# A change to a kernel

A Trainium2 kernel in Tile for eight cores. Each change is traced through the code before it is run; then its result is given, and at the end why.

## The inputs

From the reference program:

~~~python
kernel_name = 'mk_seq_preln_d1_jaxref_r8_57d99f'
~~~

The reference program's inputs, by name, type and shape, before any split over the cores:

~~~text
L0_attn_x: bfloat16 [16, 512, 128]
L0_attn_wq_w: bfloat16 [128, 128]
L0_attn_wq_b: bfloat16 [128]
L0_attn_wk_w: bfloat16 [128, 128]
L0_attn_wk_b: bfloat16 [128]
L0_attn_wv_w: bfloat16 [128, 128]
L0_attn_wv_b: bfloat16 [128]
L0_attn_wo_w: bfloat16 [128, 128]
L0_attn_wo_b: bfloat16 [128]
L0_ffn_w_gate: bfloat16 [352, 128]
L0_ffn_w_up: bfloat16 [352, 128]
L0_ffn_w_down: bfloat16 [128, 352]
~~~

## The kernel

This version passes the check below.

~~~python
import concourse.tile as tile
import concourse.bass as bass
from concourse import mybir
from concourse.kernels.custom_comms.mesh import tile_mesh_allgather_device
F32, F16, BF16, U16 = mybir.dt.float32, mybir.dt.float16, mybir.dt.bfloat16, mybir.dt.uint16
A = mybir.AluOpType
AF = mybir.ActivationFunctionType
AX = mybir.AxisListType
CORES = ("core_a", "core_b", "hbm")
ONE_DOWN = 1.0 - 2.0**-12
def input_shard_spec():
    return {"L0_attn_x": (CORES, None, None)}
def kernel(tc, ins, outs):
    nc = tc.nc
    x_in = ins["L0_attn_x"]
    out = outs[0]
    V, S, G, T = nc.vector, nc.scalar, nc.gpsimd, nc.tensor
    from contextlib import ExitStack
    ctx = ExitStack()
    with ctx:
        cst = ctx.enter_context(tc.sbuf_pool(name="cst", bufs=1))
        wk = ctx.enter_context(tc.sbuf_pool(name="wk", bufs=4))
        psA = ctx.enter_context(tc.psum_pool(name="psA", bufs=4))
        psC = ctx.enter_context(tc.psum_pool(name="psC", bufs=4))
        def pm(shape, dt, name):
            return psC.tile(shape, dt, name=name, tag="m")
        x_sb = cst.tile([128, 2, 4, 128], BF16, name="x_sb")
        for b in range(2):
            nc.sync.dma_start(out=x_sb[:, b], in_=x_in[b].rearrange("(p t) f -> p t f", t=4))
        w_sb = {}
        for i, n in enumerate(("wq", "wk", "wv", "wo")):
            w_sb[n] = cst.tile([128, 128], BF16, name=n + "_sb")
            (nc.scalar if i % 2 else nc.gpsimd).dma_start(out=w_sb[n][:], in_=ins[f"L0_attn_{n}_w"][:, :])
        bq = cst.tile([64, 2], BF16, name="bq")
        bk = cst.tile([64, 2], BF16, name="bk")
        bo = cst.tile([128, 1], BF16, name="bo")
        bv = cst.tile([1, 128], BF16, name="bv")
        with nc.allow_non_contiguous_dma(reason="small bias"):
            nc.gpsimd.dma_start(out=bq[:], in_=ins["L0_attn_wq_b"][:].rearrange("(h d) -> d h", h=2))
            nc.gpsimd.dma_start(out=bk[:], in_=ins["L0_attn_wk_b"][:].rearrange("(h d) -> d h", h=2))
            nc.gpsimd.dma_start(out=bo[:], in_=ins["L0_attn_wo_b"][:].rearrange("(d o) -> d o", o=1))
            nc.gpsimd.dma_start(out=bv[:], in_=ins["L0_attn_wv_b"][:].rearrange("(o d) -> o d", o=1))
        wgu = cst.tile([128, 6, 128], BF16, name="wgu")
        V.memset(wgu[96:128, 2, :], 0.0)
        V.memset(wgu[96:128, 5, :], 0.0)
        for j, n in enumerate(("w_gate", "w_up")):
            w = ins[f"L0_ffn_{n}"]
            nc.scalar.dma_start(out=wgu[:, 3 * j:3 * j + 2, :], in_=w[0:256, :].rearrange("(t p) f -> p t f", p=128))
            nc.scalar.dma_start(out=wgu[0:96, 3 * j + 2, :], in_=w[256:352, :])
        wd = cst.tile([128, 352], BF16, name="wd")
        nc.scalar.dma_start(out=wd[:], in_=ins["L0_ffn_w_down"][:, :])
        idb = cst.tile([128, 128], BF16, name="idb")
        idh = cst.tile([128, 128], F16, name="idh")
        cen = cst.tile([128, 128], BF16, name="cen")
        ones = cst.tile([1, 128], BF16, name="ones")
        mhalf = cst.tile([128, 8], F32, name="mhalf")
        G.memset(idb[:], 0.0)
        G.affine_select(out=idb[:], in_=idb[:], compare_op=A.not_equal, fill=1.0, base=0, pattern=[[-1, 128]], channel_multiplier=1)
        G.memset(cen[:], -1.0 / 128)
        G.affine_select(out=cen[:], in_=cen[:], compare_op=A.not_equal, fill=127.0 / 128, base=0, pattern=[[-1, 128]], channel_multiplier=1)
        V.tensor_copy(out=idh[:], in_=idb[:])
        V.memset(ones[:], 1.0)
        V.memset(mhalf[:], -0.5)
        bqs = cst.tile([64, 2], F32, name="bqs")
        bkf = cst.tile([64, 2], F32, name="bkf")
        V.tensor_scalar(out=bqs[:], in0=bq[:], scalar1=0.125, scalar2=None, op0=A.mult)
        V.tensor_copy(out=bkf[:], in_=bk[:])
        bob = cst.tile([128, 128], BF16, name="bob")
        V.tensor_copy(out=bob[:], in_=bo[:].broadcast_to([128, 128]))
        xn = cst.tile([128, 2, 4, 128], F16, name="xn")
        st = cst.tile([128, 8, 6], F32, name="st")
        mv = cst.tile([128, 8, 2], F32, name="mv")
        rs1 = cst.tile([128, 8], F32, name="rs1")
        for b in range(2):
            for t in range(4):
                i = b * 4 + t
                V.bn_stats(out=st[:, i, :], in_=x_sb[:, b, t, :])
                V.bn_aggr(out=mv[:, i, :], in_=st[:, i, :])
            sl = slice(b * 4, b * 4 + 4)
            V.tensor_scalar(out=rs1[:, sl], in0=mv[:, sl, 1], scalar1=1e-5, scalar2=None, op0=A.add)
            G.tensor_tensor(out=rs1[:, sl], in0=rs1[:, sl], in1=mhalf[:, sl], op=A.pow)
            for t in range(4):
                i = b * 4 + t
                V.tensor_scalar(out=xn[:, b, t, :], in0=x_sb[:, b, t, :], scalar1=mv[:, i, 0:1], scalar2=rs1[:, i:i + 1],
                                op0=A.subtract, op1=A.mult)
        wT = {}
        for n in ("wq", "wk", "wv", "wo"):
            p = pm([128, 128], BF16, "p_wt")
            T.transpose(p[:], w_sb[n][:], idb[:])
            wT[n] = cst.tile([128, 128], BF16, name=n + "T")
            S.copy(out=wT[n][:], in_=p[:])
        pwoc = pm([128, 128], F32, "p_woc")
        T.matmul(pwoc[:], lhsT=w_sb["wo"][:], rhs=cen[:], start=True, stop=True)
        woh = cst.tile([128, 128], F16, name="woh")
        wol = cst.tile([128, 128], F16, name="wol")
        V.tensor_copy(out=woh[:], in_=pwoc[:])
        V.tensor_tensor(out=wol[:], in0=pwoc[:], in1=woh[:], op=A.subtract)
        xT = cst.tile([128, 2, 512], BF16, name="xT")
        xnT = cst.tile([128, 2, 512], F16, name="xnT")
        for b in range(2):
            p = pm([128, 4, 128], BF16, "p_xT")
            for t in range(4):
                T.transpose(p[:, t, :], x_sb[:, b, t, :], idb[:])
            S.copy(out=xT[:, b, :], in_=p[:].rearrange("p t f -> p (t f)"))
        qT = cst.tile([65, 2, 2, 512], F16, name="qT")
        kT = cst.tile([65, 2, 2, 512], F16, name="kT")
        va = cst.tile([128, 2, 4, 2, 65], F16, name="va")
        V.memset(kT[64:65], 1.0)
        G.memset(va[:], 1.0)
        for b in range(2):
            p = pm([128, 4, 128], F16, "p_xnT")
            for t in range(4):
                T.transpose(p[:, t, :], xn[:, b, t, :], idh[:])
            V.tensor_copy(out=xnT[:, b, :], in_=p[:].rearrange("p t f -> p (t f)"))
            for h in range(2):
                hs = slice(h * 64, h * 64 + 64)
                pq = pm([64, 512], F32, "p_q")
                T.matmul(pq[:], lhsT=wT["wq"][:, hs], rhs=xnT[:, b, :], start=True, stop=True)
                S.activation(out=qT[0:64, b, h, :], in_=pq[:], func=AF.Identity, scale=0.125, bias=bqs[:, h:h + 1])
                pk = pm([64, 512], F32, "p_k")
                T.matmul(pk[:], lhsT=wT["wk"][:, hs], rhs=xnT[:, b, :], start=True, stop=True)
                S.activation(out=kT[0:64, b, h, :], in_=pk[:], func=AF.Identity, bias=bkf[:, h:h + 1])
            pv = pm([128, 4, 2, 64], F32, "p_v")
            for t in range(4):
                o = pv[:, t].rearrange("p h d -> p (h d)")
                T.matmul(o, lhsT=xnT[:, b, t * 128:(t + 1) * 128], rhs=wT["wv"][:], start=True, stop=False)
                T.matmul(o, lhsT=ones[:], rhs=bv[:], start=False, stop=True)
            S.copy(out=va[:, b, :, :, 0:64], in_=pv[:])
        on = cst.tile([128, 2, 4, 128], F16, name="on")
        last_exp = None
        for b in range(2):
            for h in range(2):
                mc = wk.tile([128, 4], F16, name="mc")
                for t in range(4):
                    pl = psA.tile([128, 512], F32, name="pl", tag="L")
                    T.matmul(pl[:], lhsT=qT[0:64, b, h, t * 128:(t + 1) * 128], rhs=kT[0:64, b, h, :], start=True, stop=True)
                    V.tensor_reduce(out=mc[:, t:t + 1], in_=pl[:], axis=AX.X, op=A.max, negate=True)
                pr = pm([128, 512], F32, "p_mr")
                for t in range(4):
                    T.matmul(pr[64:65, t * 128:(t + 1) * 128], lhsT=mc[:, t:t + 1], rhs=idh[:], start=True, stop=True)
                V.tensor_copy(out=qT[64:65, b, h, :], in_=pr[64:65, :])
                ex = wk.tile([128, 4, 512], F16, name="ex")
                for t in range(4):
                    pe = psA.tile([128, 512], F32, name="pe", tag="L")
                    T.matmul(pe[:], lhsT=kT[:, b, h, t * 128:(t + 1) * 128], rhs=qT[:, b, h, :], start=True, stop=True)
                    last_exp = S.activation(out=ex[:, t, :], in_=pe[:], func=AF.Exp)
                po = pm([128, 4, 65], F32, "p_o")
                for t in range(4):
                    for j in range(4):
                        T.matmul(po[:, t, :], lhsT=ex[:, j, t * 128:(t + 1) * 128], rhs=va[:, b, j, h, :], start=(j == 0), stop=(j == 3))
                ri = wk.tile([128, 4, 1], F32, name="ri")
                V.reciprocal(out=ri[:], in_=po[:, :, 64:65])
                V.tensor_tensor(out=on[:, b, :, h * 64:h * 64 + 64], in0=po[:, :, 0:64], in1=ri[:].broadcast_to([128, 4, 64]), op=A.mult)
        def fp4_round(xnv, n, nb, s_b, dst, tag, eng):
            E = wk.tile([128, n], BF16, name="E" + tag)
            S.activation(out=E[:], in_=xnv, func=AF.Abs, scale=512.0)
            V.tensor_scalar(out=E[:], in0=E[:], scalar1=640.0, scalar2=None, op0=A.max)
            t = wk.tile([128, n], F16, name="t" + tag)
            V.tensor_tensor(out=t[:], in0=xnv, in1=E[:], op=A.add)
            q = wk.tile([128, n], BF16, name="q" + tag)
            V.tensor_tensor(out=q[:], in0=t[:], in1=E[:], op=A.subtract)
            eng.tensor_tensor(out=dst, in0=q[:].rearrange("p (b k) -> p b k", k=16), in1=s_b, op=A.mult)
        def quant_w(src, n, tag, dst):
            nb = n // 16
            v = src.rearrange("p (b k) -> p b k", k=16)
            am = wk.tile([128, nb, 1], F32, name="am" + tag)
            V.tensor_reduce(out=am[:, :, 0], in_=v, axis=AX.X, op=A.max, apply_absolute_value=True)
            s = wk.tile([128, nb, 1], F32, name="s" + tag)
            V.tensor_scalar(out=s[:], in0=am[:], scalar1=1.0 / 6, scalar2=1e-12, op0=A.mult, op1=A.max)
            iv = wk.tile([128, nb, 1], F32, name="iv" + tag)
            V.reciprocal(out=iv[:], in_=s[:])
            xv = wk.tile([128, n], F32, name="xv" + tag)
            V.scalar_tensor_tensor(out=xv[:].rearrange("p (b k) -> p b k", k=16), in0=v, scalar=ONE_DOWN,
                                   in1=iv[:].broadcast_to([128, nb, 16]), op0=A.mult, op1=A.mult)
            fp4_round(xv[:], n, nb, s[:].broadcast_to([128, nb, 16]), dst.rearrange("p (b k) -> p b k", k=16), tag, G)
        wguq = cst.tile([128, 6, 128], F16, name="wguq")
        quant_w(wgu[:].rearrange("p t f -> p (t f)"), 768, "gu", wguq[:].rearrange("p t f -> p (t f)"))
        wdq = cst.tile([128, 384], BF16, name="wdq")
        G.memset(wdq[:, 352:384], 0.0)
        quant_w(wd[:], 352, "wd", wdq[:, 0:352])
        wguT = cst.tile([128, 768], F16, name="wguT")
        for j in range(2):
            p = pm([128, 3, 128], F16, "p_wgu")
            for t in range(3):
                T.transpose(p[:, t, :], wguq[:, 3 * j + t, :], idh[:])
            S.copy(out=wguT[:, j * 384:(j + 1) * 384], in_=p[:].rearrange("p t f -> p (t f)"))
        wdT = cst.tile([128, 3, 128], BF16, name="wdT")
        p = pm([128, 3, 128], BF16, "p_wd")
        for t in range(3):
            T.transpose(p[:, t, :], wdq[:, t * 128:(t + 1) * 128], idb[:])
        S.copy(out=wdT[:], in_=p[:])
        onT = cst.tile([128, 2, 512], F16, name="onT")
        xqT = cst.tile([128, 2, 512], F16, name="xqT")
        hq = cst.tile([128, 8, 384], BF16, name="hq")
        G.memset(hq[:, :, 352:384], 0.0)
        y = cst.tile([128, 2, 4, 128], BF16, name="y")
        NOSYNC = mybir.DependencyInfo(mybir.DependencyClass.NoSync, mybir.DependencyReason.DATA)
        for b in range(2):
            p = pm([128, 4, 128], F16, "p_onT")
            for t in range(4):
                T.transpose(p[:, t, :], on[:, b, t, :], idh[:])
            S.copy(out=onT[:, b, :], in_=p[:].rearrange("p t f -> p (t f)"))
            px = pm([128, 4, 128], F32, "p_x1")
            for t in range(4):
                ts_ = slice(t * 128, (t + 1) * 128)
                T.matmul(px[:, t, :], lhsT=xT[:, b, ts_], rhs=cen[:], start=True, stop=False)
                T.matmul(px[:, t, :], lhsT=bob[:], rhs=cen[:], start=False, stop=False)
                T.matmul(px[:, t, :], lhsT=onT[:, b, ts_], rhs=wol[:], start=False, stop=False)
                T.matmul(px[:, t, :], lhsT=onT[:, b, ts_], rhs=woh[:], start=False, stop=True)
            ss = wk.tile([128, 4], F32, name="ss")
            junk = wk.tile([128, 128], F16, name="junk")
            for t in range(4):
                S.activation(out=junk[:], in_=px[:, t, :], func=AF.Square, accum_out=ss[:, t:t + 1])
            va2 = wk.tile([128, 4], F32, name="va2")
            G.tensor_scalar(out=va2[:], in0=ss[:], scalar1=1.0 / 128, scalar2=1e-5, op0=A.mult, op1=A.add)
            rs2 = wk.tile([128, 4], F32, name="rs2")
            G.tensor_tensor(out=rs2[:], in0=va2[:], in1=mhalf[:, 0:4], op=A.pow)
            sd = wk.tile([128, 4, 1], F32, name="sd")
            V.scalar_tensor_tensor(out=sd[:, :, 0], in0=va2[:], scalar=1e-12, in1=rs2[:], op0=A.mult, op1=A.mult)
            am = wk.tile([128, 4, 8], F32, name="amx")
            V.tensor_reduce(out=am[:], in_=px[:].rearrange("p t (b k) -> p t b k", k=16), axis=AX.X, op=A.max, apply_absolute_value=True)
            s = wk.tile([128, 4, 8], F32, name="sx")
            V.scalar_tensor_tensor(out=s[:], in0=am[:], scalar=1.0 / 6, in1=sd[:].broadcast_to([128, 4, 8]), op0=A.mult, op1=A.max)
            iv = wk.tile([128, 32, 1], F32, name="ivx")
            s32 = s[:].rearrange("p t (b o) -> p (t b) o", o=1)
            V.reciprocal(out=iv[:], in_=s32)
            xv = wk.tile([128, 512], F32, name="xvx")
            V.scalar_tensor_tensor(out=xv[:].rearrange("p (b k) -> p b k", k=16), in0=px[:].rearrange("p t (b k) -> p (t b) k", k=16),
                                   scalar=1.0, in1=iv[:].broadcast_to([128, 32, 16]), op0=A.mult, op1=A.mult)
            xq = wk.tile([128, 4, 128], F16, name="xq")
            fp4_round(xv[:], 512, 32, s32.broadcast_to([128, 32, 16]), xq[:].rearrange("p t (b k) -> p (t b) k", k=16), "x", G)
            p = pm([128, 4, 128], F16, "p_xqT")
            for t in range(4):
                T.transpose(p[:, t, :], xq[:, t, :], idh[:])
            S.copy(out=xqT[:, b, :], in_=p[:].rearrange("p t f -> p (t f)"))
            for tp in range(2):
                hh = wk.tile([128, 704], F32, name="hh")
                for u in range(2):
                    t = 2 * tp + u
                    lt = xqT[:, b, t * 128:(t + 1) * 128]
                    pg = psA.tile([128, 352], F32, name="pg", tag="L")
                    T.matmul(pg[:], lhsT=lt, rhs=wguT[:, 0:352], start=True, stop=True)
                    pu = psA.tile([128, 352], F32, name="pu", tag="L")
                    T.matmul(pu[:], lhsT=lt, rhs=wguT[:, 384:736], start=True, stop=True)
                    sg = wk.tile([128, 352], F32, name="sg")
                    si = S.activation(out=sg[:], in_=pg[:], func=AF.Silu, scale=rs2[:, t:t + 1])
                    tc.add_manual_dep(si.ins, last_exp.ins.name, NOSYNC, reason="exp before silu")
                    V.scalar_tensor_tensor(out=hh[:, u * 352:(u + 1) * 352], in0=pu[:], scalar=rs2[:, t:t + 1], in1=sg[:], op0=A.mult, op1=A.mult)
                am = wk.tile([128, 44, 1], F32, name="amh")
                hv = hh[:].rearrange("p (b k) -> p b k", k=16)
                V.tensor_reduce(out=am[:, :, 0], in_=hv, axis=AX.X, op=A.max, apply_absolute_value=True)
                s = wk.tile([128, 44, 1], F32, name="sh")
                V.tensor_scalar(out=s[:], in0=am[:], scalar1=1.0 / 6, scalar2=1e-12, op0=A.mult, op1=A.max)
                iv = wk.tile([128, 44, 1], F32, name="ivh")
                V.reciprocal(out=iv[:], in_=s[:])
                xv = wk.tile([128, 704], F32, name="xvh")
                V.scalar_tensor_tensor(out=xv[:].rearrange("p (b k) -> p b k", k=16), in0=hv, scalar=1.0,
                                       in1=iv[:].broadcast_to([128, 44, 16]), op0=A.mult, op1=A.mult)
                E = wk.tile([128, 704], BF16, name="Eh")
                S.activation(out=E[:], in_=xv[:], func=AF.Abs, scale=512.0)
                V.tensor_scalar(out=E[:], in0=E[:], scalar1=640.0, scalar2=None, op0=A.max)
                tt = wk.tile([128, 704], F16, name="th")
                V.tensor_tensor(out=tt[:], in0=xv[:], in1=E[:], op=A.add)
                q = wk.tile([128, 704], BF16, name="qh")
                V.tensor_tensor(out=q[:], in0=tt[:], in1=E[:], op=A.subtract)
                i0 = b * 4 + 2 * tp
                for u in range(2):
                    G.tensor_tensor(out=hq[:, i0 + u, 0:352].rearrange("p (b k) -> p b k", k=16),
                                    in0=q[:, u * 352:(u + 1) * 352].rearrange("p (b k) -> p b k", k=16),
                                    in1=s[:, u * 22:(u + 1) * 22, :].broadcast_to([128, 22, 16]), op=A.mult)
                    ph = pm([128, 3, 128], BF16, "p_hT")
                    for c in range(3):
                        T.transpose(ph[:, c, :], hq[:, i0 + u, c * 128:(c + 1) * 128], idb[:])
                    hT = wk.tile([128, 3, 128], BF16, name="hT")
                    S.copy(out=hT[:], in_=ph[:])
                    t = 2 * tp + u
                    py = pm([128, 128], F32, "p_y")
                    T.matmul(py[:], lhsT=idb[:], rhs=x_sb[:, b, t, :], start=True, stop=False)
                    T.matmul(py[:], lhsT=bob[:], rhs=idb[:], start=False, stop=False)
                    T.matmul(py[:], lhsT=onT[:, b, t * 128:(t + 1) * 128], rhs=wT["wo"][:], start=False, stop=False)
                    for c in range(3):
                        T.matmul(py[:], lhsT=hT[:, c, :], rhs=wdT[:, c, :], start=False, stop=(c == 2))
                    S.copy(out=y[:, b, t, :], in_=py[:])
        ya = cst.tile([128, 8, 1024], BF16, name="ya")
        tile_mesh_allgather_device(tc, ya[:], y[:].rearrange("p b t f -> p (b t f)"), "R p f -> S p R f", replica_groups=[list(range(8))])
        for r in range(8):
            eng = nc.sync if r % 2 else nc.scalar
            eng.dma_start(out=out[2 * r:2 * r + 2].rearrange("b (p t) f -> p b (t f)", t=4),
                          in_=ya[:, r, :].rearrange("p (b f) -> p b f", b=2))
~~~

## The check

Each version is built for the chip and then run in the instruction-level simulator with its race detector on. The run must end, and the outputs must be finite and agree with the reference within bounds. A version can fail by a data race, a semaphore race, a deadlock, NaN or inf, wrong values, a read of memory that it has not written, or a refusal by the build. The simulator fills memory that was never written with NaN and refuses most reads of bytes that still belong to an earlier tile. Tile gives a tile its slot at its first write; tiles of one tag take their slots in the order in which the code first writes them, while other ready work may be reordered; a deadlock over slots is found when the kernel is built.

## Change 1, to the kernel above

~~~diff
--- before.py
+++ after.py
@@ -1,15 +1,19 @@
 import concourse.tile as tile
 import concourse.bass as bass
 from concourse import mybir
-from concourse.kernels.custom_comms.mesh import tile_mesh_allgather_device
-F32, F16, BF16, U16 = mybir.dt.float32, mybir.dt.float16, mybir.dt.bfloat16, mybir.dt.uint16
+F32, F16, BF16 = mybir.dt.float32, mybir.dt.float16, mybir.dt.bfloat16
 A = mybir.AluOpType
 AF = mybir.ActivationFunctionType
 AX = mybir.AxisListType
 CORES = ("core_a", "core_b", "hbm")
 ONE_DOWN = 1.0 - 2.0**-12
 def input_shard_spec():
-    return {"L0_attn_x": (CORES, None, None)}
+    return {
+        "L0_attn_x": (CORES, None, None),
+        "L0_ffn_w_gate": (CORES, None),
+        "L0_ffn_w_up": (CORES, None),
+        "L0_ffn_w_down": (("core_a", "core_b"), "hbm"),
+    }
 def kernel(tc, ins, outs):
     nc = tc.nc
     x_in = ins["L0_attn_x"]
@@ -19,59 +23,65 @@
     ctx = ExitStack()
     with ctx:
         cst = ctx.enter_context(tc.sbuf_pool(name="cst", bufs=1))
-        wk = ctx.enter_context(tc.sbuf_pool(name="wk", bufs=4))
-        psA = ctx.enter_context(tc.psum_pool(name="psA", bufs=4))
-        psC = ctx.enter_context(tc.psum_pool(name="psC", bufs=4))
-        def pm(shape, dt, name):
-            return psC.tile(shape, dt, name=name, tag="m")
+        wk = ctx.enter_context(tc.sbuf_pool(name="wk", bufs=3))
+        ps = ctx.enter_context(tc.psum_pool(name="ps", bufs=2))
+        def pt(tag, shape, dt, name):
+            return ps.tile(shape, dt, name=name, tag=tag)
         x_sb = cst.tile([128, 2, 4, 128], BF16, name="x_sb")
-        for b in range(2):
-            nc.sync.dma_start(out=x_sb[:, b], in_=x_in[b].rearrange("(p t) f -> p t f", t=4))
-        w_sb = {}
-        for i, n in enumerate(("wq", "wk", "wv", "wo")):
-            w_sb[n] = cst.tile([128, 128], BF16, name=n + "_sb")
-            (nc.scalar if i % 2 else nc.gpsimd).dma_start(out=w_sb[n][:], in_=ins[f"L0_attn_{n}_w"][:, :])
-        bq = cst.tile([64, 2], BF16, name="bq")
-        bk = cst.tile([64, 2], BF16, name="bk")
+        w_sb = {n: cst.tile([128, 128], BF16, name=n + "_sb") for n in ("wq", "wk", "wv", "wo")}
+        bq = cst.tile([128, 1], BF16, name="bq")
+        bk = cst.tile([128, 1], BF16, name="bk")
         bo = cst.tile([128, 1], BF16, name="bo")
-        bv = cst.tile([1, 128], BF16, name="bv")
-        with nc.allow_non_contiguous_dma(reason="small bias"):
-            nc.gpsimd.dma_start(out=bq[:], in_=ins["L0_attn_wq_b"][:].rearrange("(h d) -> d h", h=2))
-            nc.gpsimd.dma_start(out=bk[:], in_=ins["L0_attn_wk_b"][:].rearrange("(h d) -> d h", h=2))
-            nc.gpsimd.dma_start(out=bo[:], in_=ins["L0_attn_wo_b"][:].rearrange("(d o) -> d o", o=1))
-            nc.gpsimd.dma_start(out=bv[:], in_=ins["L0_attn_wv_b"][:].rearrange("(o d) -> o d", o=1))
-        wgu = cst.tile([128, 6, 128], BF16, name="wgu")
-        V.memset(wgu[96:128, 2, :], 0.0)
-        V.memset(wgu[96:128, 5, :], 0.0)
-        for j, n in enumerate(("w_gate", "w_up")):
-            w = ins[f"L0_ffn_{n}"]
-            nc.scalar.dma_start(out=wgu[:, 3 * j:3 * j + 2, :], in_=w[0:256, :].rearrange("(t p) f -> p t f", p=128))
-            nc.scalar.dma_start(out=wgu[0:96, 3 * j + 2, :], in_=w[256:352, :])
-        wd = cst.tile([128, 352], BF16, name="wd")
-        nc.scalar.dma_start(out=wd[:], in_=ins["L0_ffn_w_down"][:, :])
+        bv = cst.tile([128, 1], BF16, name="bv")
+        wf = cst.tile([128, 176], BF16, name="wf")
+        G.memset(wf[:], 0.0)
+        def load_x(b, eng):
+            eng.dma_start(out=x_sb[:, b], in_=x_in[b].rearrange("(p t) f -> p t f", t=4))
+        def load_b(t, n, eng):
+            with nc.allow_non_contiguous_dma(reason="small bias"):
+                eng.dma_start(out=t[:], in_=ins[f"L0_attn_{n}_b"][:].rearrange("(d o) -> d o", o=1))
+        load_x(0, nc.sync)
+        load_x(1, nc.scalar)
+        for n, e in (("wq", nc.sync), ("wk", nc.scalar), ("wv", nc.sync), ("wo", nc.scalar)):
+            e.dma_start(out=w_sb[n][:], in_=ins[f"L0_attn_{n}_w"][:, :])
+        load_b(bq, "wq", nc.sync)
+        load_b(bk, "wk", nc.scalar)
+        nc.sync.dma_start(out=wf[0:44, 0:128], in_=ins["L0_ffn_w_gate"][:, :])
+        nc.scalar.dma_start(out=wf[44:88, 0:128], in_=ins["L0_ffn_w_up"][:, :])
+        nc.sync.dma_start(out=wf[96:128, :], in_=ins["L0_ffn_w_down"][:, :])
+        load_b(bv, "wv", nc.sync)
+        load_b(bo, "wo", nc.sync)
         idb = cst.tile([128, 128], BF16, name="idb")
         idh = cst.tile([128, 128], F16, name="idh")
         cen = cst.tile([128, 128], BF16, name="cen")
-        ones = cst.tile([1, 128], BF16, name="ones")
         mhalf = cst.tile([128, 8], F32, name="mhalf")
+        qT = cst.tile([65, 2, 2, 512], F16, name="qT")
+        kT = cst.tile([65, 2, 2, 512], F16, name="kT")
+        va = cst.tile([128, 2, 4, 2, 65], F16, name="va")
+        mcz = cst.tile([128, 4, 4, 65], F16, name="mcz")
+        hq = cst.tile([128, 8, 384], BF16, name="hq")
+        wfq = cst.tile([128, 192], F16, name="wfq")
+        V.memset(mhalf[:], -0.5)
+        V.memset(qT[64:65].rearrange("p a b f -> p (a b f)"), 0.0)
         G.memset(idb[:], 0.0)
         G.affine_select(out=idb[:], in_=idb[:], compare_op=A.not_equal, fill=1.0, base=0, pattern=[[-1, 128]], channel_multiplier=1)
+        V.tensor_copy(out=idh[:], in_=idb[:])
+        G.memset(kT[64:65].rearrange("p a b f -> p (a b f)"), 1.0)
+        G.memset(va[:, :, :, :, 64:65], 1.0)
+        V.memset(mcz[:], 0.0)
         G.memset(cen[:], -1.0 / 128)
         G.affine_select(out=cen[:], in_=cen[:], compare_op=A.not_equal, fill=127.0 / 128, base=0, pattern=[[-1, 128]], channel_multiplier=1)
-        V.tensor_copy(out=idh[:], in_=idb[:])
-        V.memset(ones[:], 1.0)
-        V.memset(mhalf[:], -0.5)
-        bqs = cst.tile([64, 2], F32, name="bqs")
-        bkf = cst.tile([64, 2], F32, name="bkf")
-        V.tensor_scalar(out=bqs[:], in0=bq[:], scalar1=0.125, scalar2=None, op0=A.mult)
-        V.tensor_copy(out=bkf[:], in_=bk[:])
+        G.memset(wfq[:, 176:192], 0.0)
+        G.memset(hq[:].rearrange("p i (c j) -> p i c j", c=2)[:, :, :, 176:192], 0.0)
+        bqs = cst.tile([128, 1], F32, name="bqs")
+        bkf = cst.tile([128, 1], F32, name="bkf")
+        bvf = cst.tile([128, 1], F32, name="bvf")
         bob = cst.tile([128, 128], BF16, name="bob")
-        V.tensor_copy(out=bob[:], in_=bo[:].broadcast_to([128, 128]))
         xn = cst.tile([128, 2, 4, 128], F16, name="xn")
         st = cst.tile([128, 8, 6], F32, name="st")
         mv = cst.tile([128, 8, 2], F32, name="mv")
         rs1 = cst.tile([128, 8], F32, name="rs1")
-        for b in range(2):
+        def ln_stats(b):
             for t in range(4):
                 i = b * 4 + t
                 V.bn_stats(out=st[:, i, :], in_=x_sb[:, b, t, :])
@@ -79,79 +89,110 @@
             sl = slice(b * 4, b * 4 + 4)
             V.tensor_scalar(out=rs1[:, sl], in0=mv[:, sl, 1], scalar1=1e-5, scalar2=None, op0=A.add)
             G.tensor_tensor(out=rs1[:, sl], in0=rs1[:, sl], in1=mhalf[:, sl], op=A.pow)
+        def ln_norm(b):
             for t in range(4):
                 i = b * 4 + t
                 V.tensor_scalar(out=xn[:, b, t, :], in0=x_sb[:, b, t, :], scalar1=mv[:, i, 0:1], scalar2=rs1[:, i:i + 1],
                                 op0=A.subtract, op1=A.mult)
         wT = {}
-        for n in ("wq", "wk", "wv", "wo"):
-            p = pm([128, 128], BF16, "p_wt")
+        def w_trans(n):
+            p = pt("m", [128, 128], BF16, "p_wt")
             T.transpose(p[:], w_sb[n][:], idb[:])
             wT[n] = cst.tile([128, 128], BF16, name=n + "T")
             S.copy(out=wT[n][:], in_=p[:])
-        pwoc = pm([128, 128], F32, "p_woc")
-        T.matmul(pwoc[:], lhsT=w_sb["wo"][:], rhs=cen[:], start=True, stop=True)
-        woh = cst.tile([128, 128], F16, name="woh")
-        wol = cst.tile([128, 128], F16, name="wol")
-        V.tensor_copy(out=woh[:], in_=pwoc[:])
-        V.tensor_tensor(out=wol[:], in0=pwoc[:], in1=woh[:], op=A.subtract)
         xT = cst.tile([128, 2, 512], BF16, name="xT")
         xnT = cst.tile([128, 2, 512], F16, name="xnT")
-        for b in range(2):
-            p = pm([128, 4, 128], BF16, "p_xT")
+        def x_trans(b):
+            p = pt("m", [128, 4, 128], BF16, "p_xT")
             for t in range(4):
                 T.transpose(p[:, t, :], x_sb[:, b, t, :], idb[:])
             S.copy(out=xT[:, b, :], in_=p[:].rearrange("p t f -> p (t f)"))
-        qT = cst.tile([65, 2, 2, 512], F16, name="qT")
-        kT = cst.tile([65, 2, 2, 512], F16, name="kT")
-        va = cst.tile([128, 2, 4, 2, 65], F16, name="va")
-        V.memset(kT[64:65], 1.0)
-        G.memset(va[:], 1.0)
-        for b in range(2):
-            p = pm([128, 4, 128], F16, "p_xnT")
+        def xn_trans(b):
+            p = pt("m", [128, 4, 128], F16, "p_xnT")
             for t in range(4):
                 T.transpose(p[:, t, :], xn[:, b, t, :], idh[:])
             V.tensor_copy(out=xnT[:, b, :], in_=p[:].rearrange("p t f -> p (t f)"))
+        def qk(b):
+            pq = pt("X", [128, 512], F32, "p_q")
+            T.matmul(pq[:], lhsT=wT["wq"][:], rhs=xnT[:, b, :], start=True, stop=True)
+            pk = pt("X", [128, 512], F32, "p_k")
+            T.matmul(pk[:], lhsT=wT["wk"][:], rhs=xnT[:, b, :], start=True, stop=True)
             for h in range(2):
                 hs = slice(h * 64, h * 64 + 64)
-                pq = pm([64, 512], F32, "p_q")
-                T.matmul(pq[:], lhsT=wT["wq"][:, hs], rhs=xnT[:, b, :], start=True, stop=True)
-                S.activation(out=qT[0:64, b, h, :], in_=pq[:], func=AF.Identity, scale=0.125, bias=bqs[:, h:h + 1])
-                pk = pm([64, 512], F32, "p_k")
-                T.matmul(pk[:], lhsT=wT["wk"][:, hs], rhs=xnT[:, b, :], start=True, stop=True)
-                S.activation(out=kT[0:64, b, h, :], in_=pk[:], func=AF.Identity, bias=bkf[:, h:h + 1])
-            pv = pm([128, 4, 2, 64], F32, "p_v")
-            for t in range(4):
-                o = pv[:, t].rearrange("p h d -> p (h d)")
-                T.matmul(o, lhsT=xnT[:, b, t * 128:(t + 1) * 128], rhs=wT["wv"][:], start=True, stop=False)
-                T.matmul(o, lhsT=ones[:], rhs=bv[:], start=False, stop=True)
+                S.activation(out=qT[0:64, b, h, :], in_=pq[hs, :], func=AF.Identity, scale=0.125, bias=bqs[hs, :])
+                if b == 0:
+                    V.tensor_scalar(out=kT[0:64, b, h, :], in0=pk[hs, :], scalar1=bkf[hs, :], scalar2=None, op0=A.add)
+                else:
+                    S.activation(out=kT[0:64, b, h, :], in_=pk[hs, :], func=AF.Identity, bias=bkf[hs, :])
+        def vproj(b):
+            pv = pt("o", [128, 4, 2, 64], F32, "p_v")
+            for t in range(4):
+                T.matmul(pv[:, t].rearrange("p h d -> p (h d)"), lhsT=xnT[:, b, t * 128:(t + 1) * 128], rhs=wT["wv"][:], start=True, stop=True)
             S.copy(out=va[:, b, :, :, 0:64], in_=pv[:])
         on = cst.tile([128, 2, 4, 128], F16, name="on")
-        last_exp = None
-        for b in range(2):
-            for h in range(2):
-                mc = wk.tile([128, 4], F16, name="mc")
-                for t in range(4):
-                    pl = psA.tile([128, 512], F32, name="pl", tag="L")
-                    T.matmul(pl[:], lhsT=qT[0:64, b, h, t * 128:(t + 1) * 128], rhs=kT[0:64, b, h, :], start=True, stop=True)
-                    V.tensor_reduce(out=mc[:, t:t + 1], in_=pl[:], axis=AX.X, op=A.max, negate=True)
-                pr = pm([128, 512], F32, "p_mr")
-                for t in range(4):
-                    T.matmul(pr[64:65, t * 128:(t + 1) * 128], lhsT=mc[:, t:t + 1], rhs=idh[:], start=True, stop=True)
-                V.tensor_copy(out=qT[64:65, b, h, :], in_=pr[64:65, :])
-                ex = wk.tile([128, 4, 512], F16, name="ex")
-                for t in range(4):
-                    pe = psA.tile([128, 512], F32, name="pe", tag="L")
-                    T.matmul(pe[:], lhsT=kT[:, b, h, t * 128:(t + 1) * 128], rhs=qT[:, b, h, :], start=True, stop=True)
-                    last_exp = S.activation(out=ex[:, t, :], in_=pe[:], func=AF.Exp)
-                po = pm([128, 4, 65], F32, "p_o")
-                for t in range(4):
-                    for j in range(4):
-                        T.matmul(po[:, t, :], lhsT=ex[:, j, t * 128:(t + 1) * 128], rhs=va[:, b, j, h, :], start=(j == 0), stop=(j == 3))
-                ri = wk.tile([128, 4, 1], F32, name="ri")
-                V.reciprocal(out=ri[:], in_=po[:, :, 64:65])
-                V.tensor_tensor(out=on[:, b, :, h * 64:h * 64 + 64], in0=po[:, :, 0:64], in1=ri[:].broadcast_to([128, 4, 64]), op=A.mult)
-        def fp4_round(xnv, n, nb, s_b, dst, tag, eng):
+        exs = {}
+        state = {}
+        def att_max(u):
+            b, h = divmod(u, 2)
+            for t in range(4):
+                pl = pt("L", [128, 512], F16, "pl")
+                T.matmul(pl[:], lhsT=qT[:, b, h, t * 128:(t + 1) * 128], rhs=kT[:, b, h, :], start=True, stop=True)
+                jk = wk.tile([128, 512], F16, name="jk")
+                V.tensor_scalar(out=jk[:], in0=pl[:], scalar1=-1.0, scalar2=None, op0=A.mult, op1=A.min,
+                                accum_out=mcz[:, u, t, 64:65])
+        def att_row(u):
+            b, h = divmod(u, 2)
+            pr = pt("m", [65, 512], F16, "p_mr")
+            for t in range(4):
+                T.transpose(pr[:, t * 128:(t + 1) * 128], mcz[:, u, t, :], idh[:])
+            V.tensor_copy(out=qT[64:65, b, h, :], in_=pr[64:65, :])
+        def att_exp(u):
+            b, h = divmod(u, 2)
+            ex = wk.tile([128, 4, 512], F16, name="ex")
+            exs[u] = ex
+            for t in range(4):
+                pe = pt("X", [128, 512], F32, "pe")
+                T.matmul(pe[:], lhsT=kT[:, b, h, t * 128:(t + 1) * 128], rhs=qT[:, b, h, :], start=True, stop=True)
+                state["exp"] = S.activation(out=ex[:, t, :], in_=pe[:], func=AF.Exp)
+        def att_out(u):
+            b, h = divmod(u, 2)
+            ex = exs[u]
+            po = pt("o", [128, 4, 65], F32, "p_o")
+            for t in range(4):
+                for j in range(4):
+                    T.matmul(po[:, t, :], lhsT=ex[:, j, t * 128:(t + 1) * 128], rhs=va[:, b, j, h, :], start=(j == 0), stop=(j == 3))
+            ri = wk.tile([128, 4, 1], F32, name="ri")
+            V.reciprocal(out=ri[:], in_=po[:, :, 64:65])
+            V.tensor_tensor(out=on[:, b, :, h * 64:h * 64 + 64], in0=po[:, :, 0:64], in1=ri[:].broadcast_to([128, 4, 64]), op=A.mult)
+        wr = cst.tile([128, 8, 152], F16, name="wr")
+        wsend = cst.tile([128, 152], F16, name="wsend")
+        wdC = cst.tile([128, 4, 32], F16, name="wdC")
+        def quant_w():
+            v = wf[:].rearrange("p (b k) -> p b k", k=16)
+            am = wk.tile([128, 11, 1], F32, name="amw")
+            V.tensor_reduce(out=am[:, :, 0], in_=v, axis=AX.X, op=A.max, apply_absolute_value=True)
+            s = wk.tile([128, 11, 1], F32, name="sw")
+            V.tensor_scalar(out=s[:], in0=am[:], scalar1=1.0 / 6, scalar2=1e-12, op0=A.mult, op1=A.max)
+            iv = wk.tile([128, 11, 1], F32, name="ivw")
+            V.reciprocal(out=iv[:], in_=s[:])
+            xv = wk.tile([128, 176], F32, name="xvw")
+            V.scalar_tensor_tensor(out=xv[:].rearrange("p (b k) -> p b k", k=16), in0=v, scalar=ONE_DOWN,
+                                   in1=iv[:].broadcast_to([128, 11, 16]), op0=A.mult, op1=A.mult)
+            fp4_round(xv[:], 176, s[:].broadcast_to([128, 11, 16]), wfq[:, 0:176].rearrange("p (b k) -> p b k", k=16), "w")
+            p = pt("m", [128, 2, 128], F16, "p_w")
+            T.transpose(p[:, 0, :], wfq[:, 0:128], idh[:])
+            T.transpose(p[0:64, 1, :], wfq[:, 128:192], idh[:])
+            T.transpose(p[64:128, 1, :], wfq[:, 128:192], idh[:])
+            V.tensor_copy(out=wsend[:, 0:88], in_=p[:, 0, 0:88])
+            V.tensor_copy(out=wsend[:, 88:152].rearrange("p (a n) -> p a n", a=2), in_=p[:, :, 96:128])
+        def send_w():
+            with tc.collective(replica_groups=[list(range(8))], shared_outs=[wr[:]], sems=1) as cc:
+                (recv,) = cc.sems
+                inc = cc.remote_dma_broadcast_einops(wr[:], wsend[:], remote_sem=recv, repeat="R p f -> S p R f")
+                cc.wait_inc(recv, 16, acquire=[wr[:]])
+            G.tensor_copy(out=wdC[0:64], in_=wr[0:64, 0::2, 120:152])
+            G.tensor_copy(out=wdC[64:128], in_=wr[64:128, 1::2, 120:152])
+        def fp4_round(xnv, n, s_b, dst, tag):
             E = wk.tile([128, n], BF16, name="E" + tag)
             S.activation(out=E[:], in_=xnv, func=AF.Abs, scale=512.0)
             V.tensor_scalar(out=E[:], in0=E[:], scalar1=640.0, scalar2=None, op0=A.max)
@@ -159,48 +200,25 @@
             V.tensor_tensor(out=t[:], in0=xnv, in1=E[:], op=A.add)
             q = wk.tile([128, n], BF16, name="q" + tag)
             V.tensor_tensor(out=q[:], in0=t[:], in1=E[:], op=A.subtract)
-            eng.tensor_tensor(out=dst, in0=q[:].rearrange("p (b k) -> p b k", k=16), in1=s_b, op=A.mult)
-        def quant_w(src, n, tag, dst):
-            nb = n // 16
-            v = src.rearrange("p (b k) -> p b k", k=16)
-            am = wk.tile([128, nb, 1], F32, name="am" + tag)
-            V.tensor_reduce(out=am[:, :, 0], in_=v, axis=AX.X, op=A.max, apply_absolute_value=True)
-            s = wk.tile([128, nb, 1], F32, name="s" + tag)
-            V.tensor_scalar(out=s[:], in0=am[:], scalar1=1.0 / 6, scalar2=1e-12, op0=A.mult, op1=A.max)
-            iv = wk.tile([128, nb, 1], F32, name="iv" + tag)
-            V.reciprocal(out=iv[:], in_=s[:])
-            xv = wk.tile([128, n], F32, name="xv" + tag)
-            V.scalar_tensor_tensor(out=xv[:].rearrange("p (b k) -> p b k", k=16), in0=v, scalar=ONE_DOWN,
-                                   in1=iv[:].broadcast_to([128, nb, 16]), op0=A.mult, op1=A.mult)
-            fp4_round(xv[:], n, nb, s[:].broadcast_to([128, nb, 16]), dst.rearrange("p (b k) -> p b k", k=16), tag, G)
-        wguq = cst.tile([128, 6, 128], F16, name="wguq")
-        quant_w(wgu[:].rearrange("p t f -> p (t f)"), 768, "gu", wguq[:].rearrange("p t f -> p (t f)"))
-        wdq = cst.tile([128, 384], BF16, name="wdq")
-        G.memset(wdq[:, 352:384], 0.0)
-        quant_w(wd[:], 352, "wd", wdq[:, 0:352])
-        wguT = cst.tile([128, 768], F16, name="wguT")
-        for j in range(2):
-            p = pm([128, 3, 128], F16, "p_wgu")
-            for t in range(3):
-                T.transpose(p[:, t, :], wguq[:, 3 * j + t, :], idh[:])
-            S.copy(out=wguT[:, j * 384:(j + 1) * 384], in_=p[:].rearrange("p t f -> p (t f)"))
-        wdT = cst.tile([128, 3, 128], BF16, name="wdT")
-        p = pm([128, 3, 128], BF16, "p_wd")
-        for t in range(3):
-            T.transpose(p[:, t, :], wdq[:, t * 128:(t + 1) * 128], idb[:])
-        S.copy(out=wdT[:], in_=p[:])
+            G.tensor_tensor(out=dst, in0=q[:].rearrange("p (b k) -> p b k", k=16), in1=s_b, op=A.mult)
         onT = cst.tile([128, 2, 512], F16, name="onT")
         xqT = cst.tile([128, 2, 512], F16, name="xqT")
-        hq = cst.tile([128, 8, 384], BF16, name="hq")
-        G.memset(hq[:, :, 352:384], 0.0)
+        woh = cst.tile([128, 128], F16, name="woh")
+        wol = cst.tile([128, 128], F16, name="wol")
         y = cst.tile([128, 2, 4, 128], BF16, name="y")
         NOSYNC = mybir.DependencyInfo(mybir.DependencyClass.NoSync, mybir.DependencyReason.DATA)
-        for b in range(2):
-            p = pm([128, 4, 128], F16, "p_onT")
+        rs2s = {}
+        def wo_center():
+            p = pt("m", [128, 128], F32, "p_woc")
+            T.matmul(p[:], lhsT=w_sb["wo"][:], rhs=cen[:], start=True, stop=True)
+            S.copy(out=woh[:], in_=p[:])
+            V.tensor_tensor(out=wol[:], in0=p[:], in1=woh[:], op=A.subtract)
+        def ln2(b):
+            p = pt("m", [128, 4, 128], F16, "p_onT")
             for t in range(4):
                 T.transpose(p[:, t, :], on[:, b, t, :], idh[:])
-            S.copy(out=onT[:, b, :], in_=p[:].rearrange("p t f -> p (t f)"))
-            px = pm([128, 4, 128], F32, "p_x1")
+            S.activation(out=onT[:, b, :], in_=p[:].rearrange("p t f -> p (t f)"), func=AF.Identity, bias=bvf[:])
+            px = pt("o", [128, 4, 128], F32, "p_x1")
             for t in range(4):
                 ts_ = slice(t * 128, (t + 1) * 128)
                 T.matmul(px[:, t, :], lhsT=xT[:, b, ts_], rhs=cen[:], start=True, stop=False)
@@ -214,76 +232,139 @@
             va2 = wk.tile([128, 4], F32, name="va2")
             G.tensor_scalar(out=va2[:], in0=ss[:], scalar1=1.0 / 128, scalar2=1e-5, op0=A.mult, op1=A.add)
             rs2 = wk.tile([128, 4], F32, name="rs2")
+            rs2s[b] = rs2
             G.tensor_tensor(out=rs2[:], in0=va2[:], in1=mhalf[:, 0:4], op=A.pow)
+            am = wk.tile([128, 4, 8], F32, name="amx")
+            V.tensor_reduce(out=am[:], in_=px[:].rearrange("p t (b k) -> p t b k", k=16), axis=AX.X, op=A.max, apply_absolute_value=True)
             sd = wk.tile([128, 4, 1], F32, name="sd")
             V.scalar_tensor_tensor(out=sd[:, :, 0], in0=va2[:], scalar=1e-12, in1=rs2[:], op0=A.mult, op1=A.mult)
-            am = wk.tile([128, 4, 8], F32, name="amx")
-            V.tensor_reduce(out=am[:], in_=px[:].rearrange("p t (b k) -> p t b k", k=16), axis=AX.X, op=A.max, apply_absolute_value=True)
             s = wk.tile([128, 4, 8], F32, name="sx")
             V.scalar_tensor_tensor(out=s[:], in0=am[:], scalar=1.0 / 6, in1=sd[:].broadcast_to([128, 4, 8]), op0=A.mult, op1=A.max)
             iv = wk.tile([128, 32, 1], F32, name="ivx")
             s32 = s[:].rearrange("p t (b o) -> p (t b) o", o=1)
             V.reciprocal(out=iv[:], in_=s32)
             xv = wk.tile([128, 512], F32, name="xvx")
-            V.scalar_tensor_tensor(out=xv[:].rearrange("p (b k) -> p b k", k=16), in0=px[:].rearrange("p t (b k) -> p (t b) k", k=16),
-                                   scalar=1.0, in1=iv[:].broadcast_to([128, 32, 16]), op0=A.mult, op1=A.mult)
+            V.tensor_tensor(out=xv[:].rearrange("p (b k) -> p b k", k=16), in0=px[:].rearrange("p t (b k) -> p (t b) k", k=16),
+                            in1=iv[:].broadcast_to([128, 32, 16]), op=A.mult)
             xq = wk.tile([128, 4, 128], F16, name="xq")
-            fp4_round(xv[:], 512, 32, s32.broadcast_to([128, 32, 16]), xq[:].rearrange("p t (b k) -> p (t b) k", k=16), "x", G)
-            p = pm([128, 4, 128], F16, "p_xqT")
+            fp4_round(xv[:], 512, s32.broadcast_to([128, 32, 16]), xq[:].rearrange("p t (b k) -> p (t b) k", k=16), "x")
+            p = pt("m", [128, 4, 128], F16, "p_xqT")
             for t in range(4):
                 T.transpose(p[:, t, :], xq[:, t, :], idh[:])
-            S.copy(out=xqT[:, b, :], in_=p[:].rearrange("p t f -> p (t f)"))
-            for tp in range(2):
-                hh = wk.tile([128, 704], F32, name="hh")
-                for u in range(2):
-                    t = 2 * tp + u
-                    lt = xqT[:, b, t * 128:(t + 1) * 128]
-                    pg = psA.tile([128, 352], F32, name="pg", tag="L")
-                    T.matmul(pg[:], lhsT=lt, rhs=wguT[:, 0:352], start=True, stop=True)
-                    pu = psA.tile([128, 352], F32, name="pu", tag="L")
-                    T.matmul(pu[:], lhsT=lt, rhs=wguT[:, 384:736], start=True, stop=True)
-                    sg = wk.tile([128, 352], F32, name="sg")
-                    si = S.activation(out=sg[:], in_=pg[:], func=AF.Silu, scale=rs2[:, t:t + 1])
-                    tc.add_manual_dep(si.ins, last_exp.ins.name, NOSYNC, reason="exp before silu")
-                    V.scalar_tensor_tensor(out=hh[:, u * 352:(u + 1) * 352], in0=pu[:], scalar=rs2[:, t:t + 1], in1=sg[:], op0=A.mult, op1=A.mult)
-                am = wk.tile([128, 44, 1], F32, name="amh")
-                hv = hh[:].rearrange("p (b k) -> p b k", k=16)
-                V.tensor_reduce(out=am[:, :, 0], in_=hv, axis=AX.X, op=A.max, apply_absolute_value=True)
-                s = wk.tile([128, 44, 1], F32, name="sh")
-                V.tensor_scalar(out=s[:], in0=am[:], scalar1=1.0 / 6, scalar2=1e-12, op0=A.mult, op1=A.max)
-                iv = wk.tile([128, 44, 1], F32, name="ivh")
-                V.reciprocal(out=iv[:], in_=s[:])
-                xv = wk.tile([128, 704], F32, name="xvh")
-                V.scalar_tensor_tensor(out=xv[:].rearrange("p (b k) -> p b k", k=16), in0=hv, scalar=1.0,
-                                       in1=iv[:].broadcast_to([128, 44, 16]), op0=A.mult, op1=A.mult)
-                E = wk.tile([128, 704], BF16, name="Eh")
-                S.activation(out=E[:], in_=xv[:], func=AF.Abs, scale=512.0)
-                V.tensor_scalar(out=E[:], in0=E[:], scalar1=640.0, scalar2=None, op0=A.max)
-                tt = wk.tile([128, 704], F16, name="th")
-                V.tensor_tensor(out=tt[:], in0=xv[:], in1=E[:], op=A.add)
-                q = wk.tile([128, 704], BF16, name="qh")
-                V.tensor_tensor(out=q[:], in0=tt[:], in1=E[:], op=A.subtract)
-                i0 = b * 4 + 2 * tp
-                for u in range(2):
-                    G.tensor_tensor(out=hq[:, i0 + u, 0:352].rearrange("p (b k) -> p b k", k=16),
-                                    in0=q[:, u * 352:(u + 1) * 352].rearrange("p (b k) -> p b k", k=16),
-                                    in1=s[:, u * 22:(u + 1) * 22, :].broadcast_to([128, 22, 16]), op=A.mult)
-                    ph = pm([128, 3, 128], BF16, "p_hT")
-                    for c in range(3):
-                        T.transpose(ph[:, c, :], hq[:, i0 + u, c * 128:(c + 1) * 128], idb[:])
-                    hT = wk.tile([128, 3, 128], BF16, name="hT")
-                    S.copy(out=hT[:], in_=ph[:])
-                    t = 2 * tp + u
-                    py = pm([128, 128], F32, "p_y")
-                    T.matmul(py[:], lhsT=idb[:], rhs=x_sb[:, b, t, :], start=True, stop=False)
-                    T.matmul(py[:], lhsT=bob[:], rhs=idb[:], start=False, stop=False)
-                    T.matmul(py[:], lhsT=onT[:, b, t * 128:(t + 1) * 128], rhs=wT["wo"][:], start=False, stop=False)
-                    for c in range(3):
-                        T.matmul(py[:], lhsT=hT[:, c, :], rhs=wdT[:, c, :], start=False, stop=(c == 2))
-                    S.copy(out=y[:, b, t, :], in_=py[:])
-        ya = cst.tile([128, 8, 1024], BF16, name="ya")
-        tile_mesh_allgather_device(tc, ya[:], y[:].rearrange("p b t f -> p (b t f)"), "R p f -> S p R f", replica_groups=[list(range(8))])
-        for r in range(8):
-            eng = nc.sync if r % 2 else nc.scalar
-            eng.dma_start(out=out[2 * r:2 * r + 2].rearrange("b (p t) f -> p b (t f)", t=4),
-                          in_=ya[:, r, :].rearrange("p (b f) -> p b f", b=2))
+            V.tensor_copy(out=xqT[:, b, :], in_=p[:].rearrange("p t f -> p (t f)"))
+        def ffn_up(b, ts):
+            n = len(ts)
+            hh = wk.tile([128, 704], F32, name="hh")
+            for u, t in enumerate(ts):
+                lt = xqT[:, b, t * 128:(t + 1) * 128]
+                pg = pt("L", [128, 352], F32, "pg")
+                T.matmul(pg[:], lhsT=lt, rhs=wr[:, :, 0:44], start=True, stop=True)
+                pu = pt("X", [128, 352], F32, "pu")
+                T.matmul(pu[:], lhsT=lt, rhs=wr[:, :, 44:88], start=True, stop=True)
+                sg = wk.tile([128, 352], F32, name="sg")
+                si = S.activation(out=sg[:], in_=pg[:], func=AF.Silu, scale=rs2s[b][:, t:t + 1])
+                tc.add_manual_dep(si.ins, state["exp"].ins.name, NOSYNC, reason="exp before silu")
+                V.scalar_tensor_tensor(out=hh[:, u * 352:(u + 1) * 352], in0=pu[:], scalar=rs2s[b][:, t:t + 1], in1=sg[:], op0=A.mult, op1=A.mult)
+            N = 352 * n
+            hv = hh[:, 0:N].rearrange("p (b k) -> p b k", k=16)
+            am = wk.tile([128, 44, 1], F32, name="amh")
+            V.tensor_reduce(out=am[:, 0:22 * n, 0], in_=hv, axis=AX.X, op=A.max, apply_absolute_value=True)
+            s = wk.tile([128, 44, 1], F32, name="sh")
+            V.tensor_scalar(out=s[:, 0:22 * n], in0=am[:, 0:22 * n], scalar1=1.0 / 6, scalar2=1e-12, op0=A.mult, op1=A.max)
+            iv = wk.tile([128, 44, 1], F32, name="ivh")
+            V.reciprocal(out=iv[:, 0:22 * n], in_=s[:, 0:22 * n])
+            xv = wk.tile([128, 704], F32, name="xvh")
+            V.tensor_tensor(out=xv[:, 0:N].rearrange("p (b k) -> p b k", k=16), in0=hv, in1=iv[:, 0:22 * n].broadcast_to([128, 22 * n, 16]), op=A.mult)
+            E = wk.tile([128, 704], BF16, name="Eh")
+            S.activation(out=E[:, 0:N], in_=xv[:, 0:N], func=AF.Abs, scale=512.0)
+            V.tensor_scalar(out=E[:, 0:N], in0=E[:, 0:N], scalar1=640.0, scalar2=None, op0=A.max)
+            tt = wk.tile([128, 704], F16, name="th")
+            V.tensor_tensor(out=tt[:, 0:N], in0=xv[:, 0:N], in1=E[:, 0:N], op=A.add)
+            q = wk.tile([128, 704], BF16, name="qh")
+            V.tensor_tensor(out=q[:, 0:N], in0=tt[:, 0:N], in1=E[:, 0:N], op=A.subtract)
+            for u, t in enumerate(ts):
+                G.tensor_tensor(out=hq[:, b * 4 + t].rearrange("p (c j) -> p c j", c=2)[:, :, 0:176].rearrange("p c (b k) -> p c b k", k=16),
+                                in0=q[:, u * 352:(u + 1) * 352].rearrange("p (c b k) -> p c b k", c=2, k=16),
+                                in1=s[:, u * 22:(u + 1) * 22, :].rearrange("p (c b) o -> p c b o", c=2).broadcast_to([128, 2, 11, 16]), op=A.mult)
+        def ffn_down(b, ts):
+            for t in ts:
+                hrow = hq[:, b * 4 + t]
+                ph = pt("m", [128, 3, 128], BF16, "p_hT")
+                T.transpose(ph[:, 0, :], hrow[:, 0:128], idb[:])
+                T.transpose(ph[:, 1, :], hrow[:, 192:320], idb[:])
+                T.transpose(ph[:, 2, :], hrow.rearrange("p (c j) -> p c j", c=2)[:, :, 128:192], idb[:])
+                hT = wk.tile([128, 3, 128], BF16, name="hT")
+                S.copy(out=hT[:], in_=ph[:])
+                py = pt("o", [128, 128], F32, "p_y")
+                T.matmul(py[:], lhsT=idb[:], rhs=x_sb[:, b, t, :], start=True, stop=False)
+                T.matmul(py[:], lhsT=bob[:], rhs=idb[:], start=False, stop=False)
+                T.matmul(py[:], lhsT=onT[:, b, t * 128:(t + 1) * 128], rhs=wT["wo"][:], start=False, stop=False)
+                T.matmul(py[:], lhsT=hT[:, 0, :], rhs=wr[:, 0::2, 88:120], start=False, stop=False)
+                T.matmul(py[:], lhsT=hT[:, 1, :], rhs=wr[:, 1::2, 88:120], start=False, stop=False)
+                T.matmul(py[:], lhsT=hT[:, 2, :], rhs=wdC[:].rearrange("p a n -> p (a n)"), start=False, stop=True)
+                S.copy(out=y[:, b, t, :], in_=py[:])
+        ln_stats(0)
+        ln_stats(1)
+        w_trans("wq")
+        w_trans("wk")
+        w_trans("wv")
+        V.tensor_scalar(out=bqs[:], in0=bq[:], scalar1=0.125, scalar2=None, op0=A.mult)
+        V.tensor_copy(out=bkf[:], in_=bk[:])
+        ln_norm(0)
+        xn_trans(0)
+        qk(0)
+        vproj(0)
+        ln_norm(1)
+        xn_trans(1)
+        att_max(0)
+        att_row(0)
+        quant_w()
+        send_w()
+        att_max(1)
+        qk(1)
+        att_exp(0)
+        vproj(1)
+        att_row(1)
+        att_max(2)
+        x_trans(0)
+        w_trans("wo")
+        V.tensor_copy(out=bvf[:], in_=bv[:])
+        V.tensor_copy(out=bob[:], in_=bo[:].broadcast_to([128, 128]))
+        wo_center()
+        att_exp(1)
+        att_out(0)
+        att_row(2)
+        att_max(3)
+        x_trans(1)
+        att_exp(2)
+        att_out(1)
+        att_row(3)
+        ln2(0)
+        att_out(2)
+        att_exp(3)
+        att_out(3)
+        pieces = [(0, (0, 1)), (0, (2, 3)), (1, (0, 1)), (1, (2, 3))]
+        ya = [cst.tile([128, 8, 128 * len(ts)], BF16, name=f"ya{i}") for i, (b, ts) in enumerate(pieces)]
+        with tc.collective(replica_groups=[list(range(8))], shared_outs=[t[:] for t in ya], sems=len(pieces)) as cc:
+            recvs = cc.sems
+            def gather(i):
+                b, ts = pieces[i]
+                cc.remote_dma_broadcast_einops(ya[i][:], y[:, b, ts[0]:ts[-1] + 1, :].rearrange("p t f -> p (t f)"), remote_sem=recvs[i], repeat="R p f -> S p R f")
+            ffn_up(0, (0, 1))
+            ln2(1)
+            ffn_up(0, (2, 3))
+            ffn_down(0, (0, 1))
+            gather(0)
+            ffn_up(1, (0, 1))
+            ffn_down(0, (2, 3))
+            gather(1)
+            ffn_up(1, (2, 3))
+            ffn_down(1, (0, 1))
+            gather(2)
+            ffn_down(1, (2, 3))
+            gather(3)
+            for i, (b, ts) in enumerate(pieces):
+                cc.wait_inc(recvs[i], 16, acquire=[ya[i][:]])
+        ov = out[:, :, :].rearrange("(r b) (p t) f -> b p r t f", b=2, t=4)
+        for i, (b, ts) in enumerate(pieces):
+            nc.sync.dma_start(out=ov[b][:, :, ts[0]:ts[-1] + 1, :].rearrange("p r t f -> p r (t f)"), in_=ya[i][:])
~~~

### Trace

1. The diff, hunk by hunk.
 - Header: the mesh helper import goes, and `input_shard_spec` shards gate, up and down.
 - Pools: `wk` has 3 buffers; one PSUM pool `ps` has bufs=2 with tags m, X, o, L.
 - Loads: biases become [128,1], and `wf` packs the weight shards.
 - Constants: `qT` row 64 is zeroed, `mcz` and `wfq` are new, and `hq` padding moves.
 - Projections: one 128-row matmul covers both heads, and the v bias moves to `onT`.
 - Attention: an F16 `pl`, `tensor_scalar` with `accum_out`, and a transpose for the max row.
 - Weights: quantize one shard, broadcast it into `wr`, and build `wdC`.
 - FFN: reads `wr`, with `hq` split 2 x 192.
 - Tail: functions in a new order, four gathers with four semaphores, and four output DMAs.

2. Shards. Gate and up are 352 x 128; over eight cores that is 44 rows, matching `wf[0:44, 0:128]` and `wf[44:88, 0:128]`. Down is 128 x 352: four row shards of 32 and two column shards of 176, matching `wf[96:128, :]`. Are rows 88-95 and columns 128-175 of rows 0-87 unwritten? `G.memset(wf[:], 0.0)` precedes all three DMAs, and Tile orders the overlapping writes.

3. Quantization. 176/16 = 11 blocks, so no block straddles a shard edge. An all-zero block gives s = 1e-12, iv = 1e12, xv = 0, E = 640, q = 0, so no NaN arises. `fp4_round` is defined after `quant_w` but called only in the later schedule, so the name exists. `wfq[:, 176:192]` is memset before the transposes.

4. Packing. `p[:, 0, :]` holds features by shard rows. The two transposes of `wfq[:,128:192]` fill partitions 0-63 and 64-127 of `p[:, 1, :]`. `wsend[:, 0:88]` is gate then up; 88:120 is down columns 0-127; 120:152 is down columns 128-191, duplicated on both halves. All 152 columns are written. Tile p is 512 bytes, within one bank.

5. Does `wr` line up with `hq`? `wr[:, :, 0:44]` at rank R gives hidden R*44+j, 352 in order. For down, R = 2*ab + hbm. `wr[:, 0::2, 88:120]` takes hbm=0, ab = 0..3, giving 128 outputs; its contraction is hidden 0-127, which is `hrow[:, 0:128]`. `wr[:, 1::2, ...]` pairs with `hrow[:, 192:320]`, hidden 176-303. The third takes hrow 128:192 on partitions 0-63 and 320:384 on 64-127, matching `wdC[0:64]` from even ranks and `wdC[64:128]` from odd. The padding columns 176:192 of each half are zeroed in `hq`. The sums are complete.

6. Are 3-D matmul operands legal? `wr[:, :, 0:44]` is [128,8,44] against out [128,352]: 352 elements on both sides, partition in dim 0. The transpose input `[:, :, 128:192]` is [128,2,64]. The Trainium skill only requires later dims to be element steps; whether the builder wants equal ranks is not printed.

7. F16 PSUM: `pl = pt("L", [128, 512], F16, "pl")` receives an ordinary matmul. The Trainium skill's PSUM page says a trn2 matmul writes fp32, with transposes excepted. So this operand is against the stated rule. The page states no builder error for it, and the printed code shows none. Numerically, if it is accepted, `pl` only yields a softmax shift, and the same shift enters every key of a row, so F16 rounding cancels. This is the main risk, category H, and it stays open. `pr` in F16 is a transpose of F16 data, which matches the exception.

8. The max. `op0=A.mult` by -1, `op1=A.min` with `accum_out=mcz[:, u, t, 64:65]` yields -max, if op1 is the reducing op. An accumulator seeded at zero would still give a harmless shift for moderate logits. Accumulation is min, not add, so lost precision is only rounding. `mcz` is memset, so the transpose of [128,65] reads written bytes, and row 64 lands at `pr[64:65]`.

9. `att_max` now reads all 65 rows. Is row 64 of `qT` already written? `V.memset(qT[64:65]...)` gives 0, and `kT[64:65]` is 1, so the product is 0. `att_row` overwrites that row after `att_max` of the same u; Tile tracks this as WAR. `att_exp(u)` follows `att_row(u)` in every case: 0, 1, 2, 3.

10. Projection partitions. `pq[hs, :]` for h=1 starts at 64, `bqs[hs, :]` at 64, output at 0. Input and bias share the start, and the V form takes `pk` from PSUM with `bkf` from SBUF. One tensor input from PSUM is allowed. `bqs` and `bkf` are computed before `qk(0)`.

11. V bias. Softmax weights sum to one, and `va[..., 64:65]` ones give the normalizer, so adding `bvf` to `onT` by feature partition is equivalent. `bvf` is written before `ln2(0)`. `va` columns 0:64 come from `vproj`, before `att_out` reads them.

12. PSUM slots. Four tags times two is eight banks; [128,512] F32 fills one. Tag X begins pq0, pk0, pq1, pk1, pe: each pair's readers precede the next writer in code. Tag o: v0, v1, po0, po1, px0, po2, po3, px1, then the eight py, with readers inside each function. Tag m likewise. Program order is therefore a valid schedule for slots.

13. SBUF rotation. `ex` with 3 slots: ex3 needs ex0's slot, freed by `att_out(0)`, which is earlier. `rs2` has two instances. `state["exp"]` at `ffn_up` is the last exp of u=3, so the NOSYNC edge points backward only.

14. PSUM accumulation. px's four groups share a bank but run one after another, each finished before the next start; py is one group with start on the idb matmul and stop on `wdC`.

15. Collectives. `cc.wait_inc(recv, 16, acquire=[wr[:]])` precedes the `wdC` copies and every `wr` read. The four later gathers each have their own `recvs[i]` and `ya[i]`, so no increment can meet another piece's wait. How much each peer adds is in the builder, not printed. Each gather follows the `ffn_down` writing its `y` slice.

16. Output. `ov[b]` sliced t = 0:2 or 2:4 merges to 256 contiguous elements, against `ya[i]` [128,8,256]. All 4 x 2 tiles are covered.

17. Weighing. Layout, slots, order and first writes close. What remains is the F16 matmul output of step 7, against a stated output rule but with no visible refusal, and lesser shape checks from step 6. The form of `att_max`, a 16-bit PSUM source feeding `tensor_scalar`, depends on it. The riskiest new access that closes is the `wr` read, ordered by `acquire=[wr[:]]`. The forecast is a pass, with a build refusal as the main alternative.

Verdict before the run: it passes the check (chance of passing: 69 in 100).

### Result

The version was refused by the build.

~~~text
AssertionError: matmul output must be fp32 out.dtype=float16
~~~

## Why change 1 failed

Another version passed the same check. Against the failing version (the hunks that bear on the fault; 4 others are left out):

~~~diff
--- before.py
+++ after.py
@@ -135,11 +135,9 @@
         def att_max(u):
             b, h = divmod(u, 2)
             for t in range(4):
-                pl = pt("L", [128, 512], F16, "pl")
+                pl = pt("L", [128, 512], F32, "pl")
                 T.matmul(pl[:], lhsT=qT[:, b, h, t * 128:(t + 1) * 128], rhs=kT[:, b, h, :], start=True, stop=True)
-                jk = wk.tile([128, 512], F16, name="jk")
-                V.tensor_scalar(out=jk[:], in0=pl[:], scalar1=-1.0, scalar2=None, op0=A.mult, op1=A.min,
-                                accum_out=mcz[:, u, t, 64:65])
+                V.tensor_reduce(out=mcz[:, u, t, 64:65], in_=pl[:], axis=AX.X, op=A.max, negate=True)
         def att_row(u):
             b, h = divmod(u, 2)
             pr = pt("m", [65, 512], F16, "p_mr")
~~~

The message is `matmul output must be fp32 out.dtype=float16`. In `att_max` the changed version allocates `pl = pt("L", [128, 512], F16, "pl")` and the next line writes it with `T.matmul(pl[:], lhsT=qT[...], rhs=kT[...], start=True, stop=True)`.

The rule comes from the message, and the Trainium skill's PSUM page says the same: on trn2 TensorE writes fp32, except for transposes, which write the input dtype uncast. The message names no tile. Of the printed `T.matmul` calls, `pl` is the only one with an F16 output: `p_q`, `p_k`, `pe`, `p_v`, `p_o`, `p_woc`, `p_x1`, `pg`, `pu` and `p_y` are all F32. The other 16-bit PSUM tiles (`p_wt`, `p_xT`, `p_xnT`, `p_mr`, `p_w`, `p_onT`, `p_xqT`, `p_hT`) are written by `T.transpose`. So `pl` is the refused output, by elimination.

The assertion stops the build at the first `att_max` call, `att_max(0)`. The earlier kernel declared `pl` as F32.

In the repair, `pl = pt("L", [128, 512], F32, "pl")` removes the cause. The swap of `V.tensor_scalar` with `accum_out` for `V.tensor_reduce(... op=A.max, negate=True)` sits in the same hunk but is not needed for this message; whether the F32 tile alone would have passed was not run.

On a chip. The build refuses this version, so no program exists and nothing reaches a chip.

The trace in hindsight. Step 7 found the line, `pl = pt("L", [128, 512], F16, "pl")`, and the rule it breaks, then left it open because "the printed code shows none" of a refusal. It assumed that a stated hardware rule goes unchecked unless the builder's check is printed. The PSUM page's engine-access table already gave the answer: this is a plain matmul with an F16 output, and no exception covers it. Step 7's sentence that the page states no error for it was also too strong: below that table the page gives the rule that a PSUM write must have a 4-byte dtype, and quotes a compiler back-end check for it. Step 17 repeated the doubt and forecast a pass.

Step 7's remark that rounding of the shift cancels was beside the point, since legality comes first.

Step 6 asked whether the strided transpose input `hrow.rearrange(...)[:, :, 128:192]` is accepted and left it unsettled. The hunk shown touches neither that line nor the `wr[:, :, 0:44]` form of the same step, and the four other hunks are not printed, so nothing shown here settles either.

Step 12's eight banks recount correctly: four tags times two buffers.

To carry over. When a change gives a PSUM tile a 16-bit dtype, check whether each writer is a `T.transpose` or a plain `T.matmul`; on trn2 a plain matmul needs an fp32 output, and the build refuses an F16 one.
